# A change to a kernel

A Trainium2 kernel in raw Bass. Each change is traced through the code before it is run; then its result is given, and at the end why.

## The inputs

From the reference program:

~~~python
kernel_name = 'mk_gnn_ffn_d1_gnn_r8_03ea4a'
~~~

The reference program's inputs, by name, type and shape:

~~~text
x: float32 [1250, 1024]
src: int32 [20000]
dst: int32 [20000]
L0_gnn_W: float32 [1024, 1024]
L0_gnn_b: float32 [1024]
L0_ffn_router_w: float32 [8, 1024]
L0_ffn_router_b: float32 [8]
L0_ffn_w1: float32 [8, 512, 1024]
L0_ffn_b1: float32 [8, 512]
L0_ffn_w2: float32 [8, 1024, 512]
L0_ffn_b2: float32 [8, 1024]
L0_ffn_ln_w: float32 [1024]
L0_ffn_ln_b: float32 [1024]
~~~

## The kernel

This version passes the check below. Parts that the changes do not touch are left out, as marked.

~~~python
from contextlib import ExitStack
import concourse.bass as bass
from concourse import mybir
from concourse.alu_op_type import AluOpType as ALU
F32 = mybir.dt.float32
F16 = mybir.dt.float16
F8 = mybir.dt.float8e4
I32 = mybir.dt.int32
U32 = mybir.dt.uint32
ACT = mybir.ActivationFunctionType
AXX = mybir.AxisListType.X
ds = bass.ds
P = 128
N = 1250
NT = -(-N // P)
NP = NT * P
D = 1024
DK = D // P
HALF = 512
E = 20000
EP = P
ET = -(-E // EP)
BIG = 1000.0
NE = 8
FF = 512
FK = FF // P
PIECES = 8
STAGES = 4
NW = 4 * NT
WD = P // 4
WK = NT * WD
MAIN = 5
RING = 16
EXTRA = 2
ETP = ET + MAIN + EXTRA
NSTEP = -(-(ET - MAIN) // EXTRA)
SPLIT = 4096
WORD = 20
NWORD = NW // WORD
OHW = P + WK
COUNT_GROUPS = (0, 1, 2, 3), (4, 5, 6, 7), (8, 9)
NG = len(COUNT_GROUPS)
PART_1, PART_2 = (0, 1), (2,)
STEP_BLOCKS = (0, 1), (2, 3), (4,), (5,), (6,), (7,), (8,), (9,)
NORM_GROUPS = (0,), (1,), (2, 3, 4, 5), (6, 7, 8, 9)
QUARTERS = 4
AGAIN = 4
WSCALE = 256.0
EPS1 = 1e-5
EPS2 = 1e-12
CT = 3
CH = CT * P
CPE = -(-N // CH)
CAP = CPE * CH
NROW = NP + CH
MAXC = NE + 2 * N // CH + 2
EXACT16 = 2048
RANGE_CONSTS, PE_CONSTS, EDGE_CONSTS, ALL_CONSTS = 4, 7, 8, 15
LAST_GROUPS = (0, 1, 2, 3), (4, 5, 6, 7), (8, 9)
ACT_TILES = (0, 1), (4, 5), (8,)
ADDED = LAST_GROUPS[0]
WHOLE = LAST_GROUPS[1] + LAST_GROUPS[2]
BASE = 336
CPT = CAP // P
BIG_STEPS = (EXACT16 // EP - 1 - MAIN) // EXTRA + 1
assert NWORD * WORD == NW and (MAIN + (BIG_STEPS - 1) * EXTRA) * EP < EXACT16
assert CPE & (CPE - 1) == 0
FIRST = 0, 1
FIRST_CH = len(FIRST) * P
FIRST_TILES = 7
PLAN = 32
EARLY = 4
W2AT = DK * FF
WB = 2 * PIECES * D
LO = PIECES * D
class Steps:
    def __init__(self, eng, sem):
        self.eng, self.sem, self.base, self.k = eng, sem, 0, 0
    def enter(self, base):
        self.base, self.k = base, 0
    def did(self, ins):
        self.k += 1
        ins.then_inc(self.sem, 1)
    def wait(self):
        self.eng.wait_ge(self.sem, self.base + self.k)
    def link(self, ins):
        self.did(ins)
        self.wait()
def build(nc, x, src, dst, dst_rows, wst, b, router_w, router_b, b1, b2, ln_w, ln_b,
          x2_rows, cw_rows, acc_rows, slot_table, out):
    ctx = ExitStack()
    with ctx:
        def sb(name, shape, dt):
            return ctx.enter_context(nc.sbuf_tensor(name, shape, dt))
        def sem(name):
            return ctx.enter_context(nc.semaphore(name))
# ... lines 97 to 102 left out
        zeros16 = early[:, at:at + P // 2].bitcast(F16)
# ... lines 104 to 114 left out
        ones16 = sb("ones16", [P, P], F16)
# ... lines 116 to 134 left out
        ct_hi = counts[:, 0:NT * NP // 2].bitcast(F16)
        ct_lo = counts[:, NT * NP // 2:].bitcast(F8)
# ... lines 137 to 148 left out
        at += 2 * NW
        bias_row = counts[0:1, 2 * NP:2 * NP + D]
        span_row = counts[:, at:at + 4 * NW]
        steps_f = span_row[:, 3 * NW:4 * NW]
# ... lines 153 to 159 left out
        words_f = counts[:, at:at + NWORD + 1]
        assert at + NWORD + 1 <= NP
        def strip_cols(w):
            at = NT * NP // 2 + w // 4 * (NP // 4) + w % 4 * 2 * MAIN
            return counts[:, at:at + 2 * MAIN]
        work = sb("work", [P, CT * D], F32)
# ... lines 166 to 180 left out
        deg_s = sb("deg_s", [P, NT], F32)
        deg_f = sb("deg_f", [P, NT], F32)
        q_dis = sb("q_dis", [P, NT], F32)
        dis = sb("dis", [P, NT], F32)
# ... lines 185 to 247 left out
        y_lo = counts[:, at:at + FK * CH // 2].bitcast(F16)
        assert at + FK * CH // 2 <= NT * NP * 3 // 4
        y_out = [work[:, i * D:(i + 1) * D] for i in range(CT)]
        b2_row = [wbuf1[:, 2 * PIECES * D + i * 2 * D:2 * PIECES * D + (i + 1) * 2 * D].bitcast(F32) for i in range(2)]
        fin = [wbuf0[:, r * 2 * D:(r + 1) * 2 * D].bitcast(F32) if r < PIECES
               else stage[:, (r - PIECES) * D:(r - PIECES + 1) * D] for r in range(NT)]
        stats5 = oh_all[:, 0:NT * 12].rearrange("p (r s) -> p r s", s=12)
        mv5 = cw2[:, 0:2 * NT].rearrange("p (r s) -> p r s", s=2)
        sum5, minus5, square5 = [cw[:, i * NT:(i + 1) * NT] for i in range(3)]
        var5, std5, rstd5, q5 = [cw2[:, (2 + i) * NT:(3 + i) * NT] for i in range(4)]
        e_hi = [w[:, 0:PIECES * D] for w in (wbuf0, wbuf1)]
        e_lo = [w[:, PIECES * D:2 * PIECES * D] for w in (wbuf0, wbuf1)]
        onehots = wbuf1[:, 0:(RING + EXTRA) * OHW]
        at = (RING + EXTRA) * OHW
        raw_counts = [wbuf1[:, at + i * 2 * NP:at + (i + 1) * 2 * NP].bitcast(F32) for i in range(2)]
        XT_AT = 2 * (NT - 2) * D
        at += 4 * NP
        raw16 = [wbuf1[:, at + i * NP:at + (i + 1) * NP] for i in range(2)]
        assert at + 2 * NP <= XT_AT
        xt = wbuf1[:, XT_AT:]
        w_hi, w_lo = e_hi[0], e_lo[0]
        hs = wbuf1
        ps = ctx.enter_context(nc.psum_tensor("ps", [P, 8 * HALF], F32))
        def bank(i, n=1):
            return ps[:, i * HALF:(i + n) * HALF]
        count_ps = [bank(0), bank(1)]
        raw_ps = [bank(2)[:, 0:WK], bank(7)[:, 0:WK]]
        xt_ps = bank(3, 2)
        lin_ps = bank(5, 2)
        misc_ps = bank(7)
        deg_lo_ps = misc_ps[:, WK:WK + NT]
        agg_ps = [bank(0, 2), bank(2, 2)]
        x2t_ps = bank(4, 2)
        router_ps = bank(6)
        rank_ps = bank(7)
        up_ps = [ps[:, c * HALF:c * HALF + CH] for c in range(FK)]
        x4_ps = [ps[:, (4 + i) * HALF:(4 + i) * HALF + CH] for i in range(2)]
        down_ps = [bank(6), bank(7)]
        act_step5 = sem("act_step5")
        agg_done = sem("agg_done")
        b_in = sem("b_in")
        bias_hi_done = sem("bias_hi_done")
        bias_in = sem("bias_in")
        bias_lo_done = sem("bias_lo_done")
        blank = sem("blank")
        chunks_done = sem("chunks_done")
        consts_done = sem("consts_done")
        consts_in = sem("consts_in")
        count_done = sem("count_done")
        count_hi_read = sem("count_hi_read")
        cols_done = sem("cols_done")
        deg_lo_added = sem("deg_lo_added")
        deg_lo_done = sem("deg_lo_done")
        lo_read = sem("lo_read")
        lo_turned = sem("lo_turned")
        raw32_done = sem("raw32_done")
        raw_lo_done = sem("raw_lo_done")
        cw_copied = sem("cw_copied")
        cw_done = sem("cw_done")
        cw_in = sem("cw_in")
        cw_stored = sem("cw_stored")
        deg_hi_done = sem("deg_hi_done")
        deg_sqrt = sem("deg_sqrt")
        deg_summed = sem("deg_summed")
        dis_done = sem("dis_done")
        down_done = sem("down_done")
        down_read = sem("down_read")
        dst_rows_in = sem("dst_rows_in")
        dve_step = sem("dve_step")
        dve_step3 = sem("dve_step3")
        dve_step4 = sem("dve_step4")
        dve_step5 = sem("dve_step5")
        e_lo_done = sem("e_lo_done")
        edges_in = sem("edges_in")
        finished = sem("finished")
        first_done = sem("first_done")
        first_hi_done = sem("first_hi_done")
        first_lo_done = sem("first_lo_done")
        gap_done = sem("gap_done")
        gap_exp = sem("gap_exp")
        gelu_done = sem("gelu_done")
        hs_hi_done = sem("hs_hi_done")
        hs_lo_done = sem("hs_lo_done")
        ids_in = sem("ids_in")
        last_adds = sem("last_adds")
        lin_done = sem("lin_done")
        lin_read = sem("lin_read")
        lnb_in = sem("lnb_in")
        mask_done = sem("mask_done")
# ... lines 337 to 406 left out
        def settle(eng):
            eng.sem_inc(carrier, 1)
        def stored(eng, r):
            eng.wait_ge(x2_first_stored, 16 * min(r, FIRST_TILES))
            eng.wait_ge(x2_stored, 16 * r + 16 * max(r - FIRST_TILES, 0))
        def words_of(eng):
            at = 2 * NW
            words = [eng.value_load(ranges[0:1, at + h:at + h + 1], min_val=0, max_val=2 ** WORD - 1) for h in range(NWORD)]
            return words, eng.value_load(ranges[0:1, at + NWORD:at + NWORD + 1], min_val=0, max_val=1)
        def extra_steps(eng, w):
            first = eng.value_load(ranges[0:1, w:w + 1], min_val=0, max_val=ET - 1)
            steps = eng.value_load(ranges[0:1, NW + w:NW + w + 1], min_val=0, max_val=SPLIT ** 2 - 1)
            return first, steps // SPLIT, steps % SPLIT
        block = ctx.enter_context(nc.Block())
        @block.gpsimd
        def _(pool):
# ... lines 423 to 433 left out
            g.affine_select(out=tri, in_=tri, compare_op=ALU.is_gt, fill=0.0, base=0,
                            pattern=[[1, NW]], channel_multiplier=-1).then_inc(consts_done, 1)
            g.iota(iota16, [[1, WK]], base=0, channel_multiplier=0,
                   allow_small_or_imprecise_dtypes=True).then_inc(consts_done, 1)
            pool.wait_ge(blank, 5)
# ... lines 439 to 451 left out
            def columns(m):
                for w in range(4 * m, 4 * m + 4):
                    first = pool.value_load(ranges[0:1, w:w + 1], min_val=0, max_val=ET - 1)
                    g.tensor_copy(strip_cols(w).rearrange("p (h k) -> p h k", h=2),
                                  edge_cols[:].rearrange("p (h k) -> p h k", h=2)[:, :, ds(first, MAIN)]
                                  ).then_inc(cols_done, 1)
# ... lines 458 to 460 left out
            def split_lo(q, hi, lo):
                s = q % STAGES
                cs = slice(q % PIECES * D, (q % PIECES + 1) * D)
                pool.wait_ge(w_hi_done, q + 1)
                g.tensor_tensor(lo[:, cs], stage[:, s * D:(s + 1) * D], hi[:, cs], ALU.subtract).then_inc(w_lo_done, 1)
            def xs_lo(m):
                pool.wait_ge(xs_hi_done, m + 1)
                g.tensor_tensor(xs[:, D:], xn, xs[:, 0:D], ALU.subtract).then_inc(xs_done, 1)
            def add_lnb(r):
                rs = slice(r * D, (r + 1) * D)
                pool.wait_ge(xn_done, NT + r + 1)
                g.tensor_tensor(t[:, rs], t[:, rs], b_row[:], ALU.add).then_inc(x1b_done, 1)
            def gather_first(i, ids, tiles):
                g.indirect_dma_start(out=gx0[i], out_offset=None, in_=x2_rows[0:CH + tiles * P, :],
                                     in_offset=bass.IndirectOffsetOnAxis(ap=ids[:, i:i + 1].bitcast(U32), axis=0)
                                     ).then_inc(gathered[i], 16)
# ... lines 477 to 499 left out
            def gather_weights(ids):
                for i in range(CT):
                    g.indirect_dma_start(out=cw_next[:, i * NE:(i + 1) * NE], out_offset=None, in_=cw_rows,
                                         in_offset=bass.IndirectOffsetOnAxis(ap=ids[:, i:i + 1].bitcast(U32), axis=0)
                                         ).then_inc(cw_in, 16)
            def gather(rows):
                for i in range(CT):
                    g.indirect_dma_start(out=rows[i], out_offset=None, in_=x2_rows,
                                         in_offset=bass.IndirectOffsetOnAxis(ap=ids[:, i:i + 1].bitcast(U32), axis=0)
                                         ).then_inc(gathered[i], 16)
            def chunk_ids(c, into):
                no = pool.value_load(chunk_at[0:1, ds(c, 1)], min_val=0, max_val=NE * CPE - 1)
                st4.did(g.tensor_copy(into[:], slot_ids[:, ds(no * CT, CT)]))
                st4.wait()
                settle(pool)
# ... lines 515 to 587 left out
            def piece(q, splits):
                if splits:
                    sp.wait_ge(w_lo_done, q - STAGES + 1)
                s = q % STAGES
                sp.dma_start(stage[:, s * D:(s + 1) * D], wst[q // PIECES, q % PIECES]).then_inc(stage_in[s], 16)
# ... lines 593 to 664 left out
        def _(act):
            a = nc.scalar
            scaled_of = Steps(act, w_scaled)
            def split_hi(q, hi):
                s, j = q % STAGES, q % PIECES
                piece = stage[:, s * D:(s + 1) * D]
                act.wait_ge(stage_in[s], (q // STAGES) * 16 + 16)
                scaled_of.link(a.activation(piece, piece, ACT.Copy, scale=WSCALE))
                a.activation(hi[:, j * D:(j + 1) * D], piece, ACT.Copy).then_inc(w_hi_done, 1)
            def sqrt_var(r):
                act.wait_ge(var_done, len(NORM_GROUPS) + r + 1)
                a.activation(std[:, 1:2], std[:, 0:1], ACT.Sqrt).then_inc(std_done, 1)
            def weight_hi(q):
                act.wait_ge(stage_in[q % STAGES], (q // STAGES) * 16 + 16)
                a.activation(w_hi[:, q * D:(q + 1) * D], stage[:, q % STAGES * D:(q % STAGES + 1) * D], ACT.Copy,
                             scale=WSCALE).then_inc(w_hi_done, 1)
            def norm_std(n):
                cs = slice(NORM_GROUPS[n][0], NORM_GROUPS[n][-1] + 1)
                act.wait_ge(var_done, n + 1)
                a.activation(std5[:, cs], var5[:, cs], ACT.Sqrt).then_inc(std_done, 1)
            def xs_hi(m):
                act.wait_ge(xn_done, m + 1)
                if m:
                    act.wait_ge(xt_done, m)
                a.activation(xs[:, 0:D], xn, ACT.Copy).then_inc(xs_hi_done, 1)
            def raw_out(w):
                m, j = w // 4, w % 4
                raw32, hi = [r[m % 2].rearrange("p (h d) -> p h d", d=P)[:, :, j * WD:(j + 1) * WD]
                             for r in (raw_counts, raw16)]
                strip = raw_ps[w % 2].rearrange("p (h d) -> p h d", d=WD)
                act.wait_ge(raw_done, w + 1)
                with act.If(big):
                    if m >= 2:
                        act.wait_ge(raw_lo_done, m - 1)
                    a.activation(raw32, strip, ACT.Copy).then_inc(raw32_done, 1)
                a.activation(hi, strip, ACT.Copy).then_inc(raw_read, 1)
            def count_hi(m, groups):
                for g in groups:
                    his = COUNT_GROUPS[g]
                    q, at = NG * m + g, m * NP + his[0] * P
                    act.wait_ge(count_done, q + 1)
                    a.activation(ct_hi[:, at:at + len(his) * P], count_ps[q % 2][:, 0:len(his) * P], ACT.Copy
                                 ).then_inc(count_hi_read, 1)
            def xt_hi(m):
                act.wait_ge(xt_done, m + 1)
                a.activation(xt[:, m % 2 * 2 * D:m % 2 * 2 * D + D], xt_ps, ACT.Copy).then_inc(xt_hi_done, 1)
            def h_out(m, lin_ps=lin_ps):
                act.wait_ge(lin_done, m + 1)
                a.activation(t[:, m * D:(m + 1) * D], lin_ps, ACT.Copy, scale=1.0 / WSCALE).then_inc(lin_read, 1)
# ... lines 714 to 764 left out
            h_out(NT - 2)
            act.wait_ge(deg_summed, 1)
            a.activation(deg_s[:], deg_f[:], ACT.Sqrt).then_inc(deg_sqrt, 1)
            act.wait_ge(spare_in, 1 + 16 * 3 * CT)
            act.wait_ge(dis_done, 1)
            def hs_hi(m):
                a.activation(hs[:, ds(m * 2 * D, D)], t[:, ds(m * D, D)], ACT.Copy,
                             scale=dis[:, ds(m, 1)]).then_inc(hs_hi_done, 1)
            act.wait_ge(lin_read, NT - 1)
            for m in range(NT - 1):
# ... lines 775 to 793 left out
            def first_turned(j):
                act.wait_ge(first_done, j + 1)
                a.activation(x4[:, j * 2 * CH:j * 2 * CH + FIRST_CH], x4_ps[j % 2][:, 0:FIRST_CH], ACT.Copy
                             ).then_inc(first_hi_done, 1)
# ... lines 798 to 805 left out
            def turned(c, j, at=0):
                act.wait_ge(x4_done, c * DK + (j + 1))
                a.activation(x4[:, j * 2 * CH + at:(2 * j + 1) * CH], x4_ps[j % 2][:, at:], ACT.Copy
                             ).then_inc(x4_hi_done, 1)
            def piece_hi(e, j, split):
                s = j % STAGES
                act.wait_ge(stage_in[s], (e + 2) * (16 * PIECES // STAGES) + 16 * (j // STAGES + 1))
                a.activation(split[:, j * D:(j + 1) * D], stage[:, s * D:(s + 1) * D], ACT.Copy,
                             scale=WSCALE).then_inc(w_hi_done, 1)
# ... lines 815 to 838 left out
            def next_bias(e, h, c0):
                act.wait_ge(y_ready_b2, c0 + 1)
                act.dma_start(b2_row[1 - h], b2[ds(e + 1, 1), :].rearrange("o d -> (o d)").partition_broadcast(P)
                              ).then_inc(b2_in[1 - h], 16)
# ... lines 843 to 873 left out
            def sums_of(n):
                for r in ACT_TILES[n]:
                    act.wait_ge(fin_in[r], 16)
                    st5.link(a.activation(junk[0], fin[r], ACT.Copy, accum_out=sum5[:, r:r + 1]))
                    st5.link(a.activation(minus5[:, r:r + 1], sum5[:, r:r + 1], ACT.Copy, scale=-1.0 / D))
                    st5.did(a.activation(junk[1], fin[r], ACT.Square, bias=minus5[:, r:r + 1],
                                         accum_out=square5[:, r:r + 1]))
                st5.wait()
                cs = slice(ACT_TILES[n][0], ACT_TILES[n][-1] + 1)
                a.activation(square5[:, cs], square5[:, cs], ACT.Copy, scale=1.0 / D).then_inc(square5_done, 1)
# ... lines 884 to 897 left out
        def _(dve):
            v = nc.vector
            step = Steps(dve, dve_step)
            def newton(r, x, q, steps):
                steps.link(v.tensor_tensor(q, r, x, ALU.mult))
                steps.link(v.tensor_tensor(q, q, r, ALU.mult))
                steps.link(v.tensor_scalar(q, q, -0.5, 1.5, ALU.mult, ALU.add))
                return v.tensor_tensor(r, r, q, ALU.mult)
            def carry_wait(col):
                v.tensor_copy(hold[:, 0:1], col)
            def layernorm_stats(xm, eps, steps):
                steps.did(v.bn_stats(stats[:, 0:6], xm[0]))
                steps.did(v.bn_stats(stats[:, 6:12], xm[1]))
                steps.wait()
                carry_wait(stats[:, 0:1])
                steps.link(v.bn_aggr(mv[:], stats[:]))
                return v.tensor_scalar(std[:, 0:1], mv[:, 1:2], eps, None, ALU.add)
            def norm_stats(n):
                for r in NORM_GROUPS[n]:
                    for h in range(2):
                        step.did(v.bn_stats(stats5[:, r, 6 * h:6 * h + 6], t[:, r * D + h * HALF:r * D + (h + 1) * HALF]))
                step.wait()
                for r in NORM_GROUPS[n]:
                    step.did(v.bn_aggr(mv5[:, r, :], stats5[:, r, :]))
                step.wait()
                cs = slice(NORM_GROUPS[n][0], NORM_GROUPS[n][-1] + 1)
                v.tensor_scalar(var5[:, cs], mv5[:, cs, 1], EPS1, None, ALU.add).then_inc(var_done, 1)
            def norm_rstd(n):
                cs = slice(NORM_GROUPS[n][0], NORM_GROUPS[n][-1] + 1)
                dve.wait_ge(std_done, n + 1)
                step.link(v.reciprocal(rstd5[:, cs], std5[:, cs]))
                step.link(newton(rstd5[:, cs], var5[:, cs], q5[:, cs], step))
            def xn_of(m):
                v.tensor_scalar(xn, t[:, m * D:(m + 1) * D], mv5[:, m, 0:1], rstd5[:, m:m + 1],
                                ALU.subtract, ALU.mult).then_inc(xn_done, 1)
            def xs_lo(m):
                dve.wait_ge(xs_hi_done, m + 1)
                v.scalar_tensor_tensor(xs[:, D:], xn, 1.0, xs[:, 0:D], ALU.mult, ALU.subtract).then_inc(xs_done, 1)
            def weight_lo(q):
                s, cs = q % STAGES, slice(q * D, (q + 1) * D)
                dve.wait_ge(w_hi_done, q + 1)
                v.scalar_tensor_tensor(w_lo[:, cs], stage[:, s * D:(s + 1) * D], WSCALE, w_hi[:, cs],
                                       ALU.mult, ALU.subtract).then_inc(w_lo_done, 1)
            v.memset(ident[:], 0.0).then_inc(blank, 1)
            v.memset(tri, 1.0).then_inc(blank, 1)
            v.memset(ident16[:], 0.0).then_inc(blank, 1)
            v.memset(zeros16[:], 0.0).then_inc(blank, 1)
            v.memset(tri16[:], 1.0).then_inc(blank, 1)
            step.did(v.memset(pow2[0:1, 0:1], 1.0))
# ... lines 947 to 978 left out
            step.wait()
            v.engine_nop().then_inc(spans_cols, 1)
            dve.wait_ge(x0_in, 16)
            norm_stats(0)
            dve.wait_ge(spans_tr, 1)
            step.did(v.tensor_reduce(span[0:NW, 0:1], misc_ps[0:NW, 0:2 * P], AXX, ALU.max))
            step.link(v.tensor_reduce(span[0:NW, 1:2], misc_ps[0:NW, 2 * P:4 * P], AXX, ALU.max))
            step.link(v.tensor_scalar(span[0:NW, 2:3], span[0:NW, 0:1], -1.0, BIG, ALU.mult, ALU.add))
            step.did(v.tensor_scalar(span[0:NW, 3:4], span[0:NW, 2:3], ET - 1.0, None, ALU.min))
# ... lines 988 to 1005 left out
            dve.wait_ge(spans_ps, 1)
            step.link(v.tensor_copy(span_row[0:1, 0:3 * NW], misc_ps[0:1, 0:3 * NW]))
            step.did(v.tensor_copy(ranges[0:1, 0:NW], span_row[0:1, 2 * NW:3 * NW]))
            step.did(v.scalar_tensor_tensor(steps_f[0:1, :], span_row[0:1, 0:NW], SPLIT + 1.0, span_row[0:1, NW:2 * NW],
# ... lines 1010 to 1023 left out
            def onehot_pair(w, src_col, key_col, slot):
                at = slot * OHW
                v.tensor_scalar(onehots[:, at:at + P], iota16[:, 0:P], src_col, None, ALU.is_equal)
                return v.tensor_scalar(onehots[:, at + P:at + OHW], iota16, float(w * WK), key_col,
                                       ALU.add, ALU.is_equal)
            extras, big = words_of(dve)
            def window_onehots(w):
                cols = strip_cols(w)
                dve.wait_ge(cols_done, w + 1)
                for u in range(MAIN):
# ... lines 1034 to 1036 left out
                    onehot_pair(w, cols[:, u:u + 1], cols[:, MAIN + u:MAIN + u + 1], n % RING).then_inc(onehot_done, 1)
                with dve.If(extras[w // WORD] // 2 ** (w % WORD) % 2):
                    first, s0, s1 = extra_steps(dve, w)
                    with dve.Fori(s0, s1) as i:
                        k = dve.snap(first + MAIN + (i - s0) * EXTRA).with_bounds(min_val=0, max_val=ETP - EXTRA)
                        for u in range(EXTRA):
                            dve.wait_ge(extra_used, i * EXTRA + (u + 1))
                            onehot_pair(w, src_lo[:, ds(k + u, 1)], key[:, ds(k + u, 1)], RING + u).then_inc(extra_done, 1)
            def count_lo(m):
                with dve.If(big):
                    dve.wait_ge(spare_in, 1)
                    dve.wait_ge(raw_read, 4 * m + 4)
                    dve.wait_ge(raw32_done, 4 * m + 4)
                    v.tensor_tensor(raw_lo, raw_counts[m % 2], raw16[m % 2], ALU.subtract).then_inc(raw_lo_done, 1)
                    for g, his in enumerate(COUNT_GROUPS):
                        n, cs = len(his) * P, slice(m * NP + his[0] * P, m * NP + (his[-1] + 1) * P)
                        dve.wait_ge(lo_turned, NG * m + g + 1)
                        v.tensor_tensor(ct_lo[:, cs], count_ps[0][:, 0:n], zero_row[:, 0:n],
                                        ALU.subtract, saturate=False).then_inc(lo_read, 1)
            def xt_lo(m):
                at = m % 2 * 2 * D
                dve.wait_ge(xt_hi_done, m + 1)
                v.tensor_tensor(xt[:, at + D:at + 2 * D], xt_ps, xt[:, at:at + D], ALU.subtract).then_inc(xt_lo_done, 1)
# ... lines 1060 to 1084 left out
                    xn_of(m + 1)
                    norms += 1
                else:
                    xn_of(m + 1)
                    window_onehots(windows[1])
                if not m:
                    weight_lo(5)
                xs_lo(m + 1)
                if not m:
                    weight_lo(6)
                    weight_lo(7)
                window_onehots(windows[2])
                if m:
                    count_lo(blocks[0] - 1)
                window_onehots(windows[3])
                if len(blocks) == 2:
                    window_onehots(windows[4])
                    window_onehots(windows[5])
                xt_lo(m + 1)
                if len(blocks) == 2:
                    window_onehots(windows[6])
                    count_lo(blocks[0])
                    window_onehots(windows[7])
            xn_of(NT - 1)
            xs_lo(NT - 1)
            count_lo(NT - 1)
            xt_lo(NT - 1)
            dve.wait_ge(deg_hi_done, 1)
            step.link(v.tensor_copy(deg_f[:], misc_ps[:, 0:NT]))
            with dve.If(big):
                dve.wait_ge(deg_lo_done, 1)
                v.tensor_tensor(deg_f[:], deg_f[:], deg_lo_ps, ALU.add).then_inc(deg_lo_added, 1)
                dve.wait_ge(deg_lo_added, 1)
            v.engine_nop().then_inc(deg_summed, 1)
            dve.wait_ge(deg_sqrt, 1)
            step.link(v.reciprocal(dis[:], deg_s[:]))
            newton(dis[:], deg_f[:], q_dis[:], step).then_inc(dis_done, 1)
            dve.wait_ge(dis_done, 1)
            def hs_lo(m):
                dve.wait_ge(hs_hi_done, m + 1)
                v.scalar_tensor_tensor(hs[:, ds(m * 2 * D + D, D)], t[:, ds(m * D, D)], dis[:, ds(m, 1)],
                                       hs[:, ds(m * 2 * D, D)], ALU.mult, ALU.subtract).then_inc(hs_lo_done, 1)
            for m in range(NT):
                hs_lo(m)
            st3 = Steps(dve, dve_step3)
            dve.wait_ge(consts_in, 16 * 5)
            dve.wait_ge(rw_hi_done, 1)
            v.scalar_tensor_tensor(rw_lo[:], rw[:], WSCALE, rw_hi[:], ALU.mult, ALU.subtract).then_inc(rw_lo_done, 1)
            st3.link(v.tensor_scalar(first_slot[:], first_slot[:], float(P), None, ALU.mult))
            st3.link(v.tensor_copy(carry[:], first_slot[:]))
            def x2t_lo(r):
                dve.wait_ge(x2t_hi_done, r + 1)
                v.tensor_tensor(x2t[:, D:], x2t_ps, x2t[:, 0:D], ALU.subtract).then_inc(x2t_lo_done, 1)
            def add_agg(r):
                dve.wait_ge(x_again0, 16)
                if r >= AGAIN:
                    dve.wait_ge(x_again1, 16)
                for n in range(2):
                    cs = slice(r * D + n * HALF, r * D + (n + 1) * HALF)
                    dve.wait_ge(agg_done, 2 * r + n + 1)
                    st3.did(v.scalar_tensor_tensor(t[:, cs], agg_ps[r % 2][:, n * HALF:(n + 1) * HALF], dis[:, r:r + 1],
# ... lines 1146 to 1197 left out
            def first_turned(j):
                dve.wait_ge(first_hi_done, j + 1)
                v.tensor_tensor(x4[:, (2 * j + 1) * CH:(2 * j + 1) * CH + FIRST_CH], x4_ps[j % 2][:, 0:FIRST_CH],
                                x4[:, j * 2 * CH:j * 2 * CH + FIRST_CH], ALU.subtract).then_inc(first_lo_done, 1)
            for r in range(NT + 2):
# ... lines 1203 to 1210 left out
                if r == NT + 1:
                    st3.wait()
                    v.engine_nop().then_inc(gap_done, 1)
                if 2 <= r:
                    place(r - 2)
# ... lines 1216 to 1262 left out
            def turned(c, j, at=0):
                dve.wait_ge(x4_hi_done, c * DK + (j + 1))
                v.tensor_tensor(x4[:, (2 * j + 1) * CH + at:(j + 1) * 2 * CH], x4_ps[j % 2][:, at:],
                                x4[:, j * 2 * CH + at:(2 * j + 1) * CH], ALU.subtract).then_inc(x4_lo_done, 1)
            def weights_of(c):
                dve.wait_ge(cw_in, c * (16 * CT) + 16 * CT)
                v.tensor_copy(cw_chunk[:], cw_next[:]).then_inc(cw_copied, 1)
            def piece_lo(e, j, split):
                hi, lo = split
                s = j % STAGES
                dve.wait_ge(w_hi_done, e * PIECES + (2 * PIECES + j + 1))
                v.scalar_tensor_tensor(lo[:, j * D:(j + 1) * D], stage[:, s * D:(s + 1) * D], WSCALE,
                                       hi[:, j * D:(j + 1) * D], ALU.mult, ALU.subtract).then_inc(e_lo_done, 1)
# ... lines 1276 to 1353 left out
            v.tensor_copy(needs[:], needs_f[:]).then_inc(needs_done, 1)
            with dve.If(more_first):
                with dve.Fori(1, end_first) as c:
                    chunk(c, 0, 0, None)
            expert(1, 1, 0, (e_hi[0], e_lo[0]))
            with dve.Fori(1, NE // 2 - 1) as pair:
                for h in range(2):
                    expert(pair * 2 + h, h, pair, (e_hi[1 - h], e_lo[1 - h]))
# ... lines 1362 to 1364 left out
            def weigh(r):
                by_act = any(r in pair for pair in ACT_TILES)
                mean, centre = (minus5[:, r:r + 1], ALU.add) if by_act else (mv5[:, r, 0:1], ALU.subtract)
                v.scalar_tensor_tensor(fin[r], fin[r], mean, lnw_row[:], centre, ALU.mult).then_inc(weighed, 1)
            for n, tiles in enumerate(LAST_GROUPS):
                own = tiles
                if n < len(ACT_TILES):
                    own = tiles[len(ACT_TILES[n]):]
                cs = slice(own[0], own[-1] + 1)
                for r in own:
                    dve.wait_ge(fin_in[r], 16)
# ... lines 1376 to 1382 left out
                if n < len(ACT_TILES):
                    st5.did(ins)
                    cs = slice(tiles[0], own[0])
                    dve.wait_ge(square5_done, n + 1)
                    ins = v.tensor_scalar(var5[:, cs], square5[:, cs], EPS2, None, ALU.add)
                    st5.wait()
                ins.then_inc(var5_done, 1)
                cs = slice(tiles[0], tiles[-1] + 1)
                for r in tiles[:-1]:
                    weigh(r)
# ... lines 1393 to 1405 left out
        def _(pe):
# ... lines 1407 to 1409 left out
            for i, vv in enumerate((first_v, last_v)):
                for h in range(2):
                    ins = nc.tensor.transpose(misc_ps[:, (2 * i + h) * P:(2 * i + h + 1) * P], vv[:, h, :], ident[:])
            ins.then_inc(spans_tr, 1)
            pe.wait_ge(spans_n, 1)
            mm(misc_ps[0:1, 0:NW], span[0:NW, 5:6], tri[0:NW, :], start=True, stop=True)
            mm(misc_ps[0:1, NW:2 * NW], span[0:NW, 5:6], ident[0:NW, 0:NW], start=True, stop=True)
            mm(misc_ps[0:1, 2 * NW:3 * NW], span[0:NW, 3:4], ident[0:NW, 0:NW], start=True,
               stop=True).then_inc(spans_ps, 1)
            def transposed(out, rows):
                for j in range(DK):
                    for h in range(2):
                        ins = mm(out[:, j * P:(j + 1) * P], rows[:, h * D + j * P:h * D + (j + 1) * P], ident16[:],
                                 start=(h == 0), stop=(h == 1), skip_group_check=True)
                return ins
            def turn(m):
                pe.wait_ge(xs_done, m + 1)
                if m:
                    pe.wait_ge(xt_lo_done, m)
                transposed(xt_ps, xs).then_inc(xt_done, 1)
            def count_window(w):
# ... lines 1431 to 1434 left out
                for u in range(MAIN):
# ... lines 1436 to 1438 left out
                    mm(o, onehots[:, at:at + P], onehots[:, at + P:at + OHW], start=(u == 0), stop=False,
                       skip_group_check=True).then_inc(onehot_used, 1)
                with pe.If(extras[w // WORD] // 2 ** (w % WORD) % 2):
                    _, s0, s1 = extra_steps(pe, w)
                    with pe.Fori(s0, s1) as i:
                        for u in range(EXTRA):
                            at = (RING + u) * OHW
                            pe.wait_ge(extra_done, i * EXTRA + (u + 1))
                            mm(o, onehots[:, at:at + P], onehots[:, at + P:at + OHW], start=False, stop=False,
                               skip_group_check=True).then_inc(extra_used, 1)
                mm(o[:, m * WD:(m + 1) * WD], ident16[:], ident16[:, j * WD:(j + 1) * WD], start=False, stop=False,
                   skip_group_check=True)
                mm(o[:, 0:1], zeros16, zeros16[:, 0:1], start=False, stop=True, skip_group_check=True).then_inc(raw_done, 1)
            def count_turn(m, groups):
                pe.wait_ge(raw_read, 4 * m + 4)
                for g in groups:
                    his, q = COUNT_GROUPS[g], NG * m + g
                    if q >= 2:
                        pe.wait_ge(count_hi_read, q - 1)
                    for i, hi in enumerate(his):
                        ins = mm(count_ps[q % 2][:, i * P:(i + 1) * P], raw16[m % 2][:, hi * P:(hi + 1) * P], ident16[:],
                                 start=True, stop=True)
                    ins.then_inc(count_done, 1)
            def count_turn_lo(m):
                with pe.If(big):
                    pe.wait_ge(raw_lo_done, m + 1)
                    pe.wait_ge(count_hi_read, NG * (m + 1))
                    for g, his in enumerate(COUNT_GROUPS):
                        if m + g:
                            pe.wait_ge(lo_read, NG * m + g)
                        for i, hi in enumerate(his):
                            ins = mm(count_ps[0][:, i * P:(i + 1) * P], raw_lo[:, hi * P:(hi + 1) * P], ident16[:],
                                     start=True, stop=True)
                        ins.then_inc(lo_turned, 1)
                    pe.wait_ge(lo_read, NG * (m + 1))
                    for r in range(NT):
                        cs = slice(m * NP + r * P, m * NP + (r + 1) * P)
                        ins = mm(deg_lo_ps[:, r:r + 1], ct_lo[:, cs], ones16[:, 0:1], start=(m == 0), stop=(m == NT - 1),
                                 skip_group_check=True)
                    if m == NT - 1:
                        ins.then_inc(deg_lo_done, 1)
            def linear(m, quarter, out=lin_ps):
                if quarter == 0:
                    pe.wait_ge(xt_lo_done, m + 1)
                    if m and out is lin_ps:
                        pe.wait_ge(lin_read, m)
                per = 2 * DK // QUARTERS
                for part in range(quarter * per, (quarter + 1) * per):
                    n, k = part // DK, part % DK
                    if m == 0 and n == 0:
                        pe.wait_ge(w_lo_done, k + 1)
                    at = m % 2 * 2 * D + k * P
                    x_hi, x_lo = xt[:, at:at + P], xt[:, at + D:at + D + P]
                    ws = slice(k * D + n * HALF, k * D + (n + 1) * HALF)
                    o = out[:, n * HALF:(n + 1) * HALF]
                    mm(o, x_hi, w_hi[:, ws], start=(k == 0), stop=False)
                    mm(o, x_hi, w_lo[:, ws], start=False, stop=False)
                    mm(o, x_lo, w_hi[:, ws], start=False, stop=False)
                    if k == DK - 1:
                        if m == 0 and n == 0:
                            pe.wait_ge(bias_in, 16)
                        ins = mm(o, ones16[0:2, :], bias2[0:2, n * HALF:(n + 1) * HALF], start=False, stop=True)
                if quarter == QUARTERS - 1:
                    ins.then_inc(lin_done, 1)
            pe.wait_ge(ranges_done, 1)
            pe.wait_ge(consts_done, ALL_CONSTS)
            turn(0)
            extras, big = words_of(pe)
            for m, blocks in enumerate(STEP_BLOCKS):
                windows = [4 * k + j for k in blocks for j in range(4)]
# ... lines 1509 to 1514 left out
                count_window(windows[2])
                if m:
                    count_turn(blocks[0] - 1, PART_2)
                    count_turn_lo(blocks[0] - 1)
                turn(m + 1)
                if len(blocks) == 2:
                    count_window(windows[3])
                linear(m, 2)
                if len(blocks) == 2:
                    count_window(windows[4])
                    count_window(windows[5])
                    count_turn(blocks[0], PART_1)
                    count_window(windows[6])
                    count_turn(blocks[0], PART_2)
                    count_turn_lo(blocks[0])
                count_window(windows[-1])
                linear(m, 3)
            linear(NT - 2, 0)
            count_turn(NT - 1, PART_1)
            linear(NT - 2, 1)
            count_turn(NT - 1, PART_2)
            count_turn_lo(NT - 1)
            turn(NT - 1)
            pe.wait_ge(count_hi_read, NG * NT)
            for r in range(NT):
                for m in range(NT):
                    cs = slice(m * NP + r * P, m * NP + (r + 1) * P)
                    ins = mm(misc_ps[:, r:r + 1], ct_hi[:, cs], ones16[:, 0:1], start=(m == 0), stop=(m == NT - 1),
                             skip_group_check=True)
            ins.then_inc(deg_hi_done, 1)
            linear(NT - 2, 2)
            linear(NT - 2, 3)
            for quarter in range(QUARTERS):
                linear(NT - 1, quarter, xt_ps)
            def aggregate(r, n):
                o = agg_ps[r % 2][:, n * HALF:(n + 1) * HALF]
                if r >= 2:
                    pe.wait_ge(var_done, len(NORM_GROUPS) + r - 1)
                for m in range(NT):
                    cs = slice(m * NP + r * P, m * NP + (r + 1) * P)
                    at = m * 2 * D + n * HALF
                    if r == 0:
                        pe.wait_ge(hs_lo_done, m + 1)
                    mm(o, ct_hi[:, cs], hs[:, at:at + HALF], start=(m == 0), stop=False, skip_group_check=True)
                    mm(o, ct_hi[:, cs], hs[:, D + at:D + at + HALF], start=False, stop=False, skip_group_check=True)
                with pe.If(big):
                    for m in range(NT):
                        cs = slice(m * NP + r * P, m * NP + (r + 1) * P)
                        at = m * 2 * D + n * HALF
                        mm(o, ct_lo[:, cs], hs[:, at:at + HALF], start=False, stop=False, skip_group_check=True)
                mm(o[:, 0:P], zeros16[:], zeros16[:], start=False, stop=True, skip_group_check=True).then_inc(agg_done, 1)
            def turn2(r):
                pe.wait_ge(xs_done, NT + r + 1)
                pe.wait_ge(x2t_lo_done, r)
                transposed(x2t_ps, xs).then_inc(x2t_done, 1)
            def route(r):
                pe.wait_ge(x2t_lo_done, r + 1)
                pe.wait_ge(mask_done, r)
                if r == 0:
                    pe.wait_ge(rw_lo_done, 1)
                o = router_ps[:, 0:NE]
                for k in range(DK):
                    hi, lo, ws = slice(k * P, (k + 1) * P), slice(D + k * P, D + (k + 1) * P), slice(k * NE, (k + 1) * NE)
                    mm(o, x2t[:, hi], rw_hi[:, ws], start=(k == 0), stop=False)
                    mm(o, x2t[:, hi], rw_lo[:, ws], start=False, stop=False)
                    ins = mm(o, x2t[:, lo], rw_hi[:, ws], start=False, stop=(k == DK - 1))
                ins.then_inc(router_done, 1)
            def rank(r):
                pe.wait_ge(mask_done, r + 1)
                pe.wait_ge(slots_done, r)
                mm(rank_ps[:, 0:NE], tri16[:], mask[:], start=True, stop=True)
                ins = mm(rank_ps[:, NE:2 * NE], ones16[:], mask[:], start=True, stop=True)
                if r == NT - 1:
                    v = N - r * P
                    ins = mm(rank_ps[:, 2 * NE:3 * NE], ones16[0:v, :], mask[0:v, :], start=True, stop=True)
                ins.then_inc(rank_done, 1)
            def turn_first(j, tiles):
                for i in tiles:
                    if j == 0:
                        pe.wait_ge(gathered[i], 16)
                    for h in range(2):
                        ins = mm(x4_ps[j % 2][:, i * P:(i + 1) * P],
                                 gx0[i].bitcast(F16)[:, h * D + j * P:h * D + (j + 1) * P],
                                 ident16[:], start=(h == 0), stop=(h == 1), skip_group_check=True)
                return ins
            pe.wait_ge(count_hi_read, NG * NT)
# ... lines 1601 to 1615 left out
            def turn4(c, j):
                pe.wait_ge(x4_lo_done, c * DK + (j + 1))
                for i in range(CT):
                    if j == 0:
                        pe.wait_ge(gathered[i], c * 16 + 16)
                    for h in range(2):
                        at = c % 2 * (2 * CT * D) + ((2 * i + h) * D + j * P)
                        ins = mm(x4_ps[j % 2][:, i * P:(i + 1) * P], rows16[:, ds(at, P)], ident16[:],
                                 start=(h == 0), stop=(h == 1), skip_group_check=True)
                ins.then_inc(x4_done, 1)
            def up(c, w, wide=CH, first=0):
                together = 3 if first else 2
                for js in [(j,) for j in range(DK - together)] + [tuple(range(DK - together, DK))]:
# ... lines 1629 to 1632 left out
                    for f in range(FK):
                        for j in js:
                            ws = j * FF + f * P
                            x_hi, x_lo = [x4[:, at + first:at + wide] for at in (2 * j * CH, (2 * j + 1) * CH)]
                            o = up_ps[f][:, first:wide]
                            mm(o, wbufs[:, ds(w + ws, P)], x_hi, start=(j == 0), stop=False)
                            mm(o, wbufs[:, ds(w + ws, P)], x_lo, start=False, stop=False)
                            ins = mm(o, wbufs[:, ds(w + (LO + ws), P)], x_hi, start=False, stop=(j == DK - 1))
                        if js[-1] == DK - 1:
                            ins.then_inc(up_done, 1)
            def up_rest(c, w):
                pe.wait_ge(x4_lo_done, c * DK + (DK + 2))
                def step(j):
                    for f in range(FK):
                        ws, ws_lo = [ds(w + j * FF + (at + f * P), P) for at in (0, LO)]
                        x_hi, x_lo = [x4[:, ds(j * (2 * CH) + at, CH - BASE)] for at in (BASE, CH + BASE)]
                        o = up_ps[f][:, BASE:CH]
                        first = isinstance(j, int)
                        mm(o, wbufs[:, ws], x_hi, start=first, stop=False, skip_group_check=True)
                        mm(o, wbufs[:, ws], x_lo, start=False, stop=False, skip_group_check=True)
                        mm(o, wbufs[:, ws_lo], x_hi, start=False, stop=not first, skip_group_check=True)
                step(0)
                with pe.Fori(1, DK) as j:
                    step(j)
            def down(c, w, last=False):
# ... lines 1658 to 1660 left out
                for i in range(CT):
                    for n in range(2):
                        k = 2 * i + n
                        pe.wait_ge(down_read, c * (2 * CT) + (k + 1))
                        for f in range(FK):
                            if k == 0:
                                pe.wait_ge(y_lo_done, c * FK + (f + 1))
                            ys = slice(f * CH + i * P, f * CH + (i + 1) * P)
                            ws, ws_lo = [wbufs[:, ds(w + (at + W2AT + f * D + n * HALF), HALF)] for at in (0, LO)]
                            mm(down_ps[n], y_hi[:, ys], ws, start=(f == 0), stop=False)
                            mm(down_ps[n], y_hi[:, ys], ws_lo, start=False, stop=False)
# ... lines 1672 to 1675 left out
            def half_of(c):
                return pe.value_load(chunk_at[0:1, ds(c, 1)], min_val=0, max_val=NE * CPE - 1) // CPE % 2 * WB
            def weights_ready(table, c):
                need = pe.value_load(table[0:1, ds(c, 1)], min_val=FK, max_val=NE * PIECES)
                pe.wait_ge(e_lo_done, need)
                settle(pe)
# ... lines 1682 to 1714 left out
def kernel(x, src, dst, L0_gnn_W, L0_gnn_b, L0_ffn_router_w, L0_ffn_router_b, L0_ffn_w1, L0_ffn_b1, L0_ffn_w2,
# ... lines 1716 to 1723 left out
    def edge_tiles(a, behind):
        rows = np.full((ET * EP,), behind, a.dtype)
        rows[:E] = a
        return rows.reshape(ET, EP)
# ... lines 1728 to 1748 left out
    args = {k: nc.dram_tensor(k + "_in", a.shape, mybir.dt.from_np(a.dtype), kind="ExternalInput").ap()
            for k, a in arrays.items()}
    y = nc.dram_tensor("out_dram", (NP, D), F32, kind="ExternalOutput").ap()
    scratch = {
        "x2_rows": nc.dram_tensor("x2_rows", (NROW, D), F32).ap(),
        "cw_rows": nc.dram_tensor("cw_rows", (NROW, NE), F32).ap(),
        "acc_rows": nc.dram_tensor("acc_rows", (NROW, D), F32).ap(),
        "slot_table": nc.dram_tensor("slot_table", (NE * CAP, 1), I32).ap(),
# ... lines 1757 to 1761 left out
~~~

## The check

Each version is built for the chip and then run in the instruction-level simulator with its race detector on. The run must end, and the outputs must be finite and agree with the reference within bounds. A version can fail by a data race, a semaphore race, a deadlock, NaN or inf, wrong values, a read of memory that it has not written, or a refusal by the build. The simulator fills memory that was never written with NaN and refuses most reads of bytes that still belong to an earlier tile.

## Change 1, to the kernel above

~~~diff
--- before.py
+++ after.py
@@ -275,7 +275,7 @@
         xt_ps = bank(3, 2)
         lin_ps = bank(5, 2)
         misc_ps = bank(7)
-        deg_lo_ps = misc_ps[:, WK:WK + NT]
+        deg_lo_ps = misc_ps[:, 48:48 + NT]
         agg_ps = [bank(0, 2), bank(2, 2)]
         x2t_ps = bank(4, 2)
         router_ps = bank(6)
@@ -296,8 +296,6 @@
         count_done = sem("count_done")
         count_hi_read = sem("count_hi_read")
         cols_done = sem("cols_done")
-        deg_lo_added = sem("deg_lo_added")
-        deg_lo_done = sem("deg_lo_done")
         lo_read = sem("lo_read")
         lo_turned = sem("lo_turned")
         raw32_done = sem("raw32_done")
@@ -306,6 +304,7 @@
         cw_done = sem("cw_done")
         cw_in = sem("cw_in")
         cw_stored = sem("cw_stored")
+        deg_done = sem("deg_done")
         deg_hi_done = sem("deg_hi_done")
         deg_sqrt = sem("deg_sqrt")
         deg_summed = sem("deg_summed")
@@ -1111,11 +1110,8 @@
             xt_lo(NT - 1)
             dve.wait_ge(deg_hi_done, 1)
             step.link(v.tensor_copy(deg_f[:], misc_ps[:, 0:NT]))
-            with dve.If(big):
-                dve.wait_ge(deg_lo_done, 1)
-                v.tensor_tensor(deg_f[:], deg_f[:], deg_lo_ps, ALU.add).then_inc(deg_lo_added, 1)
-                dve.wait_ge(deg_lo_added, 1)
-            v.engine_nop().then_inc(deg_summed, 1)
+            dve.wait_ge(deg_done, 1)
+            v.tensor_tensor(deg_f[:], deg_f[:], deg_lo_ps, ALU.add).then_inc(deg_summed, 1)
             dve.wait_ge(deg_sqrt, 1)
             step.link(v.reciprocal(dis[:], deg_s[:]))
             newton(dis[:], deg_f[:], q_dis[:], step).then_inc(dis_done, 1)
@@ -1471,12 +1467,6 @@
                                      start=True, stop=True)
                         ins.then_inc(lo_turned, 1)
                     pe.wait_ge(lo_read, NG * (m + 1))
-                    for r in range(NT):
-                        cs = slice(m * NP + r * P, m * NP + (r + 1) * P)
-                        ins = mm(deg_lo_ps[:, r:r + 1], ct_lo[:, cs], ones16[:, 0:1], start=(m == 0), stop=(m == NT - 1),
-                                 skip_group_check=True)
-                    if m == NT - 1:
-                        ins.then_inc(deg_lo_done, 1)
             def linear(m, quarter, out=lin_ps):
                 if quarter == 0:
                     pe.wait_ge(xt_lo_done, m + 1)
@@ -1543,6 +1533,13 @@
                              skip_group_check=True)
             ins.then_inc(deg_hi_done, 1)
             linear(NT - 2, 2)
+            mm(deg_lo_ps, zeros16[:], zeros16[:, 0:NT], start=True, stop=False, skip_group_check=True)
+            with pe.If(big):
+                with pe.Fori(0, NT) as m:
+                    for r in range(NT):
+                        mm(deg_lo_ps[:, r:r + 1], ct_lo[:, ds(m * NP + r * P, P)], ones16[:, 0:1], start=False, stop=False,
+                           skip_group_check=True)
+            mm(deg_lo_ps, zeros16[:], zeros16[:, 0:NT], start=False, stop=True, skip_group_check=True).then_inc(deg_done, 1)
             linear(NT - 2, 3)
             for quarter in range(QUARTERS):
                 linear(NT - 1, quarter, xt_ps)
~~~

### Trace

1. The diff, hunk by hunk.
- Hunk 1: `deg_lo_ps` moves from bank 7 columns `WK:WK + NT` = 320:330 to columns 48:58.
- Hunk 2: semaphores `deg_lo_added` and `deg_lo_done` are removed.
- Hunk 3: semaphore `deg_done` is added.
- Hunk 4 (VectorE): the `If(big)` add and the `engine_nop` become an unconditional `wait_ge(deg_done, 1)` and an add `deg_f += deg_lo_ps` that increments `deg_summed`.
- Hunk 5 (PE): the ten `ct_lo` matmuls per block and the `deg_lo_done` increment leave `count_turn_lo`. The wait `lo_read >= NG * (m + 1)` stays.
- Hunk 6 (PE): after `linear(NT - 2, 2)` come a zero matmul into `deg_lo_ps` with `start=True`, a `Fori` of `ct_lo` matmuls under `If(big)`, and a closing zero matmul that increments `deg_done`.

2. Constants. NT = ceil(1250/128) = 10, NP = 1280, WD = 32, WK = 320, NG = 3. `bank(i)` is 512 fp32 columns, 2 KiB per partition. `misc_ps = bank(7)`. `raw_ps[1]` is bank 7 columns 0:320, so the new `deg_lo_ps` (48:58) lies inside it. The degree sums `misc_ps[:, 0:10]` and `deg_lo_ps` are disjoint columns of the same bank, on all 128 partitions, so all four quadrants.

3. Legality of the new operands. The zero matmul has lhsT `zeros16[:]` [128, 128] F16, rhs `zeros16[:, 0:10]` [128, 10], and output [128, 10] fp32 in one bank. `ct_lo` has NT*NP/4 fp32 words = 3200 words = 12800 fp8 columns. The dynamic slice runs from m=0, r=0 (0:128) through m=5, r=3 (6784:6912) to m=9, r=9 (12672:12800), which is in bounds. A register-offset lhsT under a PE loop is a printed form: `wbufs[:, ds(w + ws, P)]`. The VectorE add has one SBUF input and one PSUM input with an SBUF output, which meets the one-PSUM-input limit. `zeros16` is written by `v.memset(zeros16[:], 0.0).then_inc(blank, 1)`. Pool waits `blank >= 5` and PE waits `consts_done >= ALL_CONSTS` before `turn(0)`. The operands are legal.

4. Does the new write at 48:58 hit ScalarE's last read of `raw_ps[1]`? The last odd window is w = 39. `count_turn(9, ...)` waits `raw_read >= 4*9 + 4 = 40` on PE before any later matmul. `raw_read` rides on the last copy of `raw_out(39)`. When `big` holds, `count_turn_lo(9)` also waits `raw_lo_done >= 10`, which follows `raw32_done >= 40`. Both waits precede the new lines in PE order, so ScalarE has left bank 7.

5. Who writes `ct_lo` before the moved read? VectorE's `count_lo(m)` writes it and increments `lo_read` three times per block, under `If(big)`. PE keeps `pe.wait_ge(lo_read, NG * (m + 1))`, with values 3, 6, ..., 30. The last value is reached in `count_turn_lo(9)`, before the `Fori`. When `big` is 0 the loop is skipped and `ct_lo` is not read. `lo_read >= 30` closes it.

6. Values in the new group. The Trainium skill, "PSUM — Partial Sum Buffer", states that a first matmul clears the written-bits of the whole bank on the written quadrants, not the data. So the `start=True` zero matmul clears bank 7's bits, writes 0 to 48:58 and sets those bits. Columns 0:10 keep their finished sums, because their groups ended at m = 9. The loop matmuls add onto 0 per column, and the closing matmul adds 0. `deg_lo_ps` is always written before the unconditional add: zeros when `big` is 0, and low sums otherwise. No NaN and no wrong value arises from the arithmetic.

7. Semaphore counts. `deg_done` gets one increment, outside the `If`, and one wait at 1. `deg_summed` gets one increment, now on the add itself, and ScalarE waits for 1 before the `Sqrt` of `deg_f`. The add follows `step.link(v.tensor_copy(deg_f[:], ...))`, whose wait orders the same-engine write and read. Can PE block on VectorE while VectorE waits on `deg_done`? Between `deg_hi_done` and `deg_done`, `linear(8, 2)` has waits only for `quarter == 0` or `m == 0`, and neither holds. There is no cycle. The removed semaphores have no remaining printed user.

8. Is the VectorE read of `misc_ps[:, 0:NT]` ordered against the new PE writes to bank 7?
- PE order: 100 `ct_hi` matmuls into `misc_ps[:, r]`, the last with `.then_inc(deg_hi_done, 1)`.
- Then `linear(8, 2)`: per = 16/4 = 4, parts 8 to 11, n = 1, k = 0 to 3, twelve matmuls into bank 6, with no wait (step 7).
- Then `mm(deg_lo_ps, zeros16[:], zeros16[:, 0:NT], start=True, ...)` into bank 7, with no wait in front.
- Then the `If(big)` loop, which contains no wait, and the closing matmul, also into bank 7.
- VectorE order: `xt_lo(9)`, `dve.wait_ge(deg_hi_done, 1)`, `step.link(v.tensor_copy(deg_f[:], misc_ps[:, 0:NT]))`.

The copy is ordered after the `ct_hi` matmuls only. Its completion increments `dve_step`, which only VectorE waits on. PE waits on nothing that follows the copy until much later. In the other direction, VectorE waits on `deg_done` only after the copy. So the copy, a VectorE read of bank 7 on all quadrants, and at least two PE writes to bank 7 on all quadrants have no order either way, whether `big` is 0 or 1. The twelve matmuls of `linear(8, 2)` give a delay, not an order, and VectorE may still be in `xt_lo(9)` when `deg_hi_done` arrives.

9. Do disjoint columns save it? The same PSUM page states that two engines on one bank and quadrant collide even at disjoint columns, that colliding reads return wrong data, and that guarding must go by bank and quadrant rather than by address. Columns 0:10 and 48:58 share bank 7 and every quadrant. Before the change, the last PE write to bank 7 in this phase was the matmul carrying `deg_hi_done`, since the low sums finished earlier in `count_turn_lo(9)`. The change puts PE writes after that increment. This is an unordered PSUM bank conflict.

10. Later users of bank 7. The add reads 48:58 after `deg_done`. The following `linear(8, 3)` writes bank 6 and `linear(9, q, xt_ps)` writes banks 3 and 4. `aggregate` waits `hs_lo_done >= m + 1`, which VectorE increments after the add and after `dis_done`. `rank(r)` writes bank 7 after `mask_done`; the lines that increment it and the call order (1601 to 1615) are left out. The printed lines show no second conflict.

11. Weighing. Operands, bounds, semaphore counts, the `ct_lo` order and the values all close. One fault remains: the copy of `misc_ps[:, 0:10]` on VectorE against the zero matmuls into `misc_ps[:, 48:58]` on PE, in the same bank, with no semaphore between them. The missing order exists on every schedule and on both values of `big`. A pass would need a detector that tracks bytes only, or one that sees only actual overlap in time. The check counts bank conflicts among data races, so the forecast is a data race on PSUM bank 7.

Verdict before the run: it fails with a data race (chance of passing: 22 in 100).

### Result

The version failed with a data race.

~~~text
PsumBankConflict: PSUM bank conflict (core 0): DVE READ(ps) and the earlier PE WRITE(ps) both use PSUM bank 7, partitions 0-31, and nothing orders them: the earlier instruction is PE instruction #1096 and engine DVE is only synchronized with PE instructions through #1082.
Prior Instruction I-13890 :  PE Matmult out=[dt.float32@ps_set+3632:[[4096, 128], [1, 10]]] in=[dt.float16@rows_and_counts_set+320:[[25344, 128], [1, 10]], dt.float16@rows_and_counts_set+320:[[25344, 128], [1, 128]]] start_tensor_calc=False stop_tensor_calc=True tile_size=(128, 128) tile_position=(0, 0)  update:S[deg_done]++1
Current Instruction I-7726 : DVE TensorCopy wait:S[deg_hi_done]>=1 out=[dt.float32@deg_f_set:[[10, 128], [1, 10]]] in=[dt.float32@ps_set+3584:[[4096, 128], [1, 10]]]  update:S[dve_step]++1
~~~

## Trying a fix

Steps 8 and 9 found it: the DVE copy at ps+3584 waits for `deg_hi_done` (#1082), while the PE matmul #1096 at ps+3632, column 48 of bank 7, carries `deg_done`. PE needs a wait for the copy's completion; the whole bank is shared, so other columns would not help.

~~~diff
--- before.py
+++ after.py
@@ -305,4 +305,5 @@
         cw_in = sem("cw_in")
         cw_stored = sem("cw_stored")
+        deg_copied = sem("deg_copied")
         deg_done = sem("deg_done")
         deg_hi_done = sem("deg_hi_done")
@@ -1111,4 +1112,5 @@
             dve.wait_ge(deg_hi_done, 1)
             step.link(v.tensor_copy(deg_f[:], misc_ps[:, 0:NT]))
+            v.engine_nop().then_inc(deg_copied, 1)
             dve.wait_ge(deg_done, 1)
             v.tensor_tensor(deg_f[:], deg_f[:], deg_lo_ps, ALU.add).then_inc(deg_summed, 1)
@@ -1534,4 +1536,5 @@
             ins.then_inc(deg_hi_done, 1)
             linear(NT - 2, 2)
+            pe.wait_ge(deg_copied, 1)
             mm(deg_lo_ps, zeros16[:], zeros16[:, 0:NT], start=True, stop=False, skip_group_check=True)
             with pe.If(big):
~~~

`step.link` waits for the copy before `engine_nop` raises `deg_copied`, so every new write to bank 7 follows the read, whichever value `big` has. The copy needs only `xt_lo(9)` and `deg_hi_done`, both fed by earlier PE work; ScalarE's `xt_hi(9)` likely precedes `h_out(NT - 2)` in left-out lines, so no cycle is expected. One increment meets one wait, and the semaphore total returns to its value before the change. A hidden fault in the moved group is the remaining risk. Chance of passing: 92 in 100.

The patched version passed the check.

The run confirms that a PE wait on the copy's completion closes the conflict; the patched version was not run on a chip. The patch cures the fault. It keeps the whole change; the new group, and the PE work behind it, now start only after the copy. Putting `dve.wait_ge(deg_done, 1)` ahead of the copy should also serve. The place of ScalarE's `xt_hi(9)` was guessed from left-out lines. The loop under `If(big)` likely stayed unrun.

## Why change 1 failed

The deciding rule is in the Trainium skill, "PSUM — Partial Sum Buffer": two engines must be kept apart per bank and quadrant, whatever their columns. Before the change, `deg_hi_done` rode on the last printed PE write to bank 7 in this phase, so that one wait protected the copy.

A chip is exposed too: where the accesses overlap in time, that page reports a collision error and mostly wrong reads (not run).

The trace in hindsight. The forecast of the trace was right. Steps 8 and 9 hold and decided it. The first result settles the doubt in step 11: the detector goes by bank and order, not by bytes or overlap in time. It also shows that the build accepts the operands of step 3. The patched version passed, so no second fault showed on the path that ran, which bears out step 10 there. The `If(big)` path of steps 5 and 6 was likely not run: the gap from #1082 to #1096 is filled by the twelve matmuls of step 8 and the two zero matmuls. Step 3 rested on left-out lines for the size of `counts` and for the link from `blank` to `consts_done`; step 10 named its own gap at `rank(r)`.

To carry over. When a change adds or moves matmuls into a PSUM bank, list every VectorE or ScalarE access to that bank and quadrant, whatever its columns, and check that a semaphore orders it against each new matmul. A wait by the reader on an increment that comes before a new matmul does not by itself order the read against that matmul.
